# A change to a kernel

A Trainium2 kernel in Tile for eight cores. Each change is traced through the code before it is run; then its result is given, and at the end why.

## The inputs

From the reference program:

~~~python
kernel_name = 'mk_flamingo_gated_d1_seqx_r4_717db2'
~~~

The reference program's inputs, by name, type and shape, before any split over the cores:

~~~text
x: bfloat16 [4, 1024, 256]
ctx_1024: bfloat16 [4, 64, 256]
g_xattn: bfloat16 [1]
g_ffn: bfloat16 [1]
L0_xattn_w_qs: bfloat16 [16, 256, 64]
L0_xattn_w_ks: bfloat16 [16, 256, 64]
L0_xattn_w_vs: bfloat16 [16, 256, 64]
L0_xattn_w_proj: bfloat16 [256, 1024]
L0_xattn_b_proj: bfloat16 [256]
L0_ffn_gate_w: bfloat16 [8, 256]
L0_ffn_w1: bfloat16 [8, 256, 1024]
L0_ffn_w2: bfloat16 [8, 1024, 256]
~~~

## The kernel

This version passes the check below.

~~~python
from concourse import bass, mybir
from concourse.libnrt import ArmIdentity
from concourse.replica_groups import get_dma_mask_from_physical
F32 = mybir.dt.float32
F16 = mybir.dt.float16
BF16 = mybir.dt.bfloat16
ACT = mybir.ActivationFunctionType
ALU = mybir.AluOpType
AX = mybir.AxisListType
PS = bass.MemoryType.PSUM
I32 = mybir.dt.int32
U32 = mybir.dt.uint32
NT = 4
CAP = 96
def input_shard_spec():
    return {
        "x": (("core_a", "core_b"), "hbm", None),
        "ctx_1024": (("core_a", "core_b"), None, None),
    }
def kernel(tc, ins, outs):
    nc = tc.nc
    x, ctx = ins["x"], ins["ctx_1024"]
    wq, wk, wv = ins["L0_xattn_w_qs"], ins["L0_xattn_w_ks"], ins["L0_xattn_w_vs"]
    wp, bp = ins["L0_xattn_w_proj"], ins["L0_xattn_b_proj"]
    gw, w1, w2 = ins["L0_ffn_gate_w"], ins["L0_ffn_w1"], ins["L0_ffn_w2"]
    out = outs[0]
    with (
        tc.tile_pool(name="const", bufs=1) as cp,
        tc.tile_pool(name="act", bufs=1) as ap,
        tc.tile_pool(name="work", bufs=2) as wp_,
        tc.tile_pool(name="moe", bufs=2) as mo,
        tc.tile_pool(name="psum", bufs=1, space=PS, reuse_waits="tile") as ps,
    ):
        at_scope = tc.tile_pool(name="attn", bufs=1)
        at = at_scope.__enter__()
        def bank(shape, dtype, name, tag):
            return ps.tile(shape, dtype, name=name, tag=tag, bufs={"a": 2, "b": 2, "c": 1, "v": 2, "r": 1}[tag])
        def after(inst, earlier):
            tc.add_manual_dep(inst.ins, earlier.ins.name, mybir.DependencyInfo(mybir.DependencyClass.NoSync, mybir.DependencyReason.DATA),
                              reason="issue order")
        nc.scalar.preload_act_table_set("natural_log_exp_and_others")
        xs = cp.tile([128, NT, 256], BF16, name="xs")
        xv = x[:, :, :].rearrange("b (p t) d -> (b p) t d", t=NT)
        nc.sync.dma_start(out=xs[:, 0:2], in_=xv[:, 0:2])
        nc.scalar.dma_start(out=xs[:, 2:4], in_=xv[:, 2:4])
        cs = at.tile([64, 256], BF16, name="cs")
        nc.scalar.dma_start(out=cs[:], in_=ctx[:, :, :].rearrange("b m d -> (b m) d"))
        gx = cp.tile([128, 2], BF16, name="gx")
        nc.gpsimd.dma_start(out=gx[:, 0:1], in_=ins["g_xattn"][:].rearrange("(o d) -> o d", o=1).broadcast_to([128, 1]))
        nc.gpsimd.dma_start(out=gx[:, 1:2], in_=ins["g_ffn"][:].rearrange("(o d) -> o d", o=1).broadcast_to([128, 1]))
        wq_s = at.tile([128, 2, 1024], BF16, name="wq_s")
        wk_s = at.tile([128, 2, 1024], BF16, name="wk_s")
        for i in range(2):
            for d, w in ((wq_s, wq), (wk_s, wk)):
                for c in range(2):
                    nc.sync.dma_start(out=d[:, c, i * 512:(i + 1) * 512].rearrange("p (h k) -> p h k", k=64),
                                      in_=w[i * 8:(i + 1) * 8, c * 128:(c + 1) * 128, :].rearrange("h p k -> p h k"))
        wv_s = at.tile([128, 2, 16, 64], BF16, name="wv_s")
        for c in range(2):
            nc.sync.dma_start(out=wv_s[:, c], in_=wv[:, c * 128:(c + 1) * 128, :].rearrange("h p k -> p h k"))
        wpT = at.tile([128, 8, 256], BF16, name="wpT")
        nc.sync.dma_start(out=wpT[:], in_=wp[:, :], transpose=True)
        w1_s = cp.tile([128, 8, 2, 1024], BF16, name="w1_s")
        w2_s = cp.tile([128, 8, 8, 256], BF16, name="w2_s")
        for e in range(8):
            nc.sync.dma_start(out=w1_s[:, e], in_=w1[e, :, :].rearrange("(c p) f -> p c f", p=128))
            nc.sync.dma_start(out=w2_s[:, e], in_=w2[e, :, :].rearrange("(j p) d -> p j d", p=128))
        warm = cp.tile([128, 512], BF16, name="warm")
        nc.vector.memset(warm[:], 0.0)
        idf = cp.tile([128, 128], F16, name="idf")
        nc.gpsimd.memset(idf[:], 0.0)
        nc.gpsimd.affine_select(out=idf[:], in_=idf[:], compare_op=ALU.not_equal, fill=1.0,
                                base=0, pattern=[[-1, 128]], channel_multiplier=1)
        idb = cp.tile([128, 128], BF16, name="idb")
        nc.gpsimd.tensor_copy(idb[:], idf[:])
        epst = cp.tile([128, 1], F32, name="epst")
        nc.vector.memset(epst[:], 1e-5)
        kbd = at.tile([128, 8, 128], F16, name="kbd")
        nc.vector.memset(kbd[:], 0.0)
        vbd = at.tile([128, 8, 128], F16, name="vbd")
        nc.vector.memset(vbd[:], 0.0)
        mx = at.tile([128, NT, 128], BF16, name="mx")
        nc.vector.memset(mx[:], 0.0)
        bp_s = at.tile([128, 256], BF16, name="bp_s")
        nc.gpsimd.dma_start(out=bp_s[:], in_=bp[:].rearrange("(o d) -> o d", o=1).broadcast_to([128, 256]))
        gw_s = cp.tile([8, 256], BF16, name="gw_s")
        nc.gpsimd.dma_start(out=gw_s[:], in_=gw[:, :])
        nind = at.tile([128, 8, 2, 64], BF16, name="nind")
        nc.gpsimd.memset(nind[:], 0.0)
        nc.gpsimd.affine_select(out=nind[:], in_=nind[:], compare_op=ALU.not_equal, fill=-1.0,
                                base=0, pattern=[[-2, 8], [-1, 2], [0, 64]], channel_multiplier=1)
        ones_bd = cp.tile([128, 128], F16, name="ones_bd")
        nc.gpsimd.memset(ones_bd[:], 0.0)
        nc.gpsimd.memset(ones_bd[0:64, 0:64], 1.0)
        nc.gpsimd.memset(ones_bd[64:128, 64:128], 1.0)
        ones_f = cp.tile([128, 128], F16, name="ones_f")
        nc.gpsimd.memset(ones_f[:], 1.0)
        ust = cp.tile([128, 128], F16, name="ust")
        nc.gpsimd.affine_select(out=ust[:], in_=ones_f[:], compare_op=ALU.is_gt, fill=0.0,
                                base=0, pattern=[[1, 128]], channel_multiplier=-1)
        io_i = cp.tile([128, CAP], I32, name="io_i")
        nc.gpsimd.iota(io_i[:], pattern=[[1, CAP]], base=1, channel_multiplier=0)
        io1 = cp.tile([128, CAP], F16, name="io1")
        nc.gpsimd.tensor_copy(io1[:], io_i[:])
        ip_i = cp.tile([128, 1], I32, name="ip_i")
        nc.gpsimd.iota(ip_i[:], pattern=[[0, 1]], base=1, channel_multiplier=1)
        sid = cp.tile([128, 1], F32, name="sid")
        nc.gpsimd.tensor_copy(sid[:], ip_i[:])
        ie_i = cp.tile([128, 2, 2, 8], I32, name="ie_i")
        nc.gpsimd.iota(ie_i[:], pattern=[[0, 2], [0, 2], [1, 8]], base=0, channel_multiplier=0)
        ioe = cp.tile([128, 2, 2, 8], F32, name="ioe")
        nc.gpsimd.tensor_copy(ioe[:], ie_i[:])
        eo_i = cp.tile([128, 2, 8], I32, name="eo_i")
        nc.gpsimd.iota(eo_i[:], pattern=[[0, 2], [CAP, 8]], base=-1, channel_multiplier=0)
        eoff = cp.tile([128, 2, 8], F32, name="eoff")
        nc.gpsimd.tensor_copy(eoff[:], eo_i[:])
        mhalf = cp.tile([128, 2], F32, name="mhalf")
        nc.gpsimd.memset(mhalf[:], -0.5)
        mone = cp.tile([128, 2], F32, name="mone")
        nc.gpsimd.memset(mone[:], -1.0)
        euler = cp.tile([128, 2], F32, name="euler")
        nc.gpsimd.memset(euler[:], 2.718281828459045)
        xn = at.tile([128, NT, 256], F16, name="xn")
        st1 = ap.tile([128, NT, 6], F32, name="st1")
        mv1 = ap.tile([128, NT, 2], F32, name="mv1")
        rs1 = ap.tile([128, NT], F32, name="rs1")
        def act_rstd(mv, rs, g):
            sl = slice(2 * g, 2 * g + 2)
            lv = wp_.tile([128, 2], F32, name="lv")
            nc.scalar.activation(lv[:], mv[:, sl, 1], ACT.Ln, bias=epst[:])
            nc.scalar.activation(rs[:, sl], lv[:], ACT.Exp, scale=-0.5)
        for g in range(2):
            for t in (2 * g, 2 * g + 1):
                nc.vector.bn_stats(st1[:, t, :], xs[:, t, :])
                nc.vector.bn_aggr(mv1[:, t, :], st1[:, t, :])
            act_rstd(mv1, rs1, g)
            for t in (2 * g, 2 * g + 1):
                nc.vector.tensor_scalar(xn[:, t, :], xs[:, t, :], mv1[:, t, 0:1], rs1[:, t:t + 1],
                                        op0=ALU.subtract, op1=ALU.mult)
        tga = cp.tile([128, 2], F32, name="tga")
        nc.vector.tensor_scalar(tga[:], gx[:], 30.0, None, op0=ALU.min)
        nc.scalar.activation(tga[:], tga[:], ACT.Exp, scale=2.0)
        nc.vector.tensor_scalar(tga[:], tga[:], 1.0, None, op0=ALU.add)
        nc.vector.reciprocal(tga[:], tga[:])
        tg = cp.tile([128, 2], F32, name="tg")
        nc.vector.tensor_scalar(tg[:], tga[:], -2.0, 1.0, op0=ALU.mult, op1=ALU.add)
        bg = at.tile([128, 256], F32, name="bg")
        nc.gpsimd.tensor_scalar(bg[:], bp_s[:], tg[:, 0:1], None, op0=ALU.mult)
        xsb = at.tile([128, NT, 256], F32, name="xsb")
        for t in range(NT):
            nc.gpsimd.tensor_tensor(xsb[:, t, :], xs[:, t, :], bg[:], op=ALU.add)
        xnT = at.tile([128, 2, 512], F16, name="xnT")
        ctT = at.tile([128, 2, 128], BF16, name="ctT")
        gT = cp.tile([128, 2, 8], F16, name="gT")
        qT = at.tile([128, 8, 512], F16, name="qT")
        mxT = at.tile([128, 512], BF16, name="mxT")
        ao = at.tile([128, 8, 512], F16, name="ao")
        x1 = ap.tile([128, NT, 256], F16, name="x1")
        xn2 = ap.tile([128, NT, 256], F16, name="xn2")
        st2 = ap.tile([128, NT, 6], F32, name="st2")
        mv2 = ap.tile([128, NT, 2], F32, name="mv2")
        rs2 = ap.tile([128, NT], F32, name="rs2")
        lg = ap.tile([128, NT, 8], F32, name="lg")
        v8 = ap.tile([128, NT, 8], F32, name="v8")
        ix8 = ap.tile([128, NT, 8], U32, name="ix8")
        mk = ap.tile([128, NT, 2, 8], F32, name="mk")
        mskp = ap.tile([128, 2, 3, 8], F16, name="mskp")
        nc.gpsimd.memset(mskp[:], 0.0)
        cw = ap.tile([128, NT, 8], F32, name="cw")
        sidx = ap.tile([128, 2, 2], I32, name="sidx")
        swt = ap.tile([128, 2, 2], F32, name="swt")
        cnt = ap.tile([128, 2, 8], F32, name="cnt")
        rk = ap.tile([128, NT, 8], F32, name="rk")
        def transpose_xn(g):
            px = bank([128, 2, 256], F16, "px", "rv"[g])
            for c in range(2):
                for t in range(2):
                    nc.tensor.transpose(px[:, c, t * 128:(t + 1) * 128], xn[:, 2 * g + t, c * 128:(c + 1) * 128], idf[:])
            (nc.scalar.copy if g else nc.vector.tensor_copy)(xnT[:, :, g * 256:(g + 1) * 256], px[:])
        def keys(hf):
            pk = bank([128, 4, 64], F32, "pk", "c")
            for j in range(4):
                for c in range(2):
                    nc.tensor.matmul(pk[:, j, :], wk_s[:, c, (hf * 4 + j) * 128:(hf * 4 + j + 1) * 128], ctT[:, c, 0:64],
                                     start=(c == 0), stop=(c == 1))
            copy = nc.scalar.copy if hf else nc.vector.tensor_copy
            copy(kbd[0:64, hf * 4:hf * 4 + 4, 0:64], pk[0:64])
            copy(kbd[64:128, hf * 4:hf * 4 + 4, 64:128], pk[64:128])
        def queries(g, j0, eng=None, tag="v"):
            if True:
                pq = bank([128, 2, 256], F32, "pq", tag)
                for j in range(2):
                    for c in range(2):
                        nc.tensor.matmul(pq[:, j, :], wq_s[:, c, (j0 + j) * 128:(j0 + j + 1) * 128],
                                         xnT[:, c, g * 256:(g + 1) * 256], start=(c == 0), stop=(c == 1))
                (eng.tensor_copy if eng else nc.scalar.copy)(qT[:, j0:j0 + 2, g * 256:(g + 1) * 256], pq[:])
        s1s, pms = {}, {}
        def s1_pe(hf, t, tag="a"):
            s1 = s1s[hf, t] = bank([128, 4, 128], F32, "s1", tag)
            for j in range(4):
                nc.tensor.matmul(s1[:, j, :], qT[:, hf * 4 + j, t * 128:(t + 1) * 128], kbd[:, hf * 4 + j, :],
                                 start=True, stop=True)
        def max_dve(hf, t):
            nc.vector.tensor_reduce(mx[:, t, hf * 8:hf * 8 + 8], s1s[hf, t][:].rearrange("p j (h m) -> p (j h) m", h=2),
                                    axis=AX.X, op=ALU.max)
        def mx_pe(g):
            pm = pms[g] = bank([128, 2, 128], BF16, "pm", "a")
            for t in range(2):
                nc.tensor.transpose(pm[:, t, :], mx[:, 2 * g + t, :], idb[:])
        def mx_dve(g):
            nc.vector.tensor_copy(mxT[:, g * 256:(g + 1) * 256], pms[g][:].rearrange("p t m -> p (t m)"))
        exps, avs, lns, rcs, qss = {}, {}, {}, {}, {}
        def s2_pe(g, j0):
            tk = slice(g * 256, (g + 1) * 256)
            s2 = exps[g, j0] = bank([128, 2, 256], F32, "s2", "b")
            for j in range(2):
                nc.tensor.matmul(s2[:, j, :], kbd[:, j0 + j, :], qT[:, j0 + j, tk], start=(j == 0), stop=False,
                                 skip_group_check=True)
        def s2_max_pe(g, j0):
            for j in range(2):
                nc.tensor.matmul(exps[g, j0][:, j, :], nind[:, j0 + j].rearrange("p a m -> p (a m)"),
                                 mxT[:, g * 256:(g + 1) * 256], start=False, stop=True, skip_group_check=True)
        def exp_act(g, j0):
            pT = wp_.tile([128, 2, 256], F16, name="pT", bufs=5)
            nc.scalar.activation(pT[:], exps[g, j0][:], ACT.Exp)
            exps[g, j0] = pT
        def sm_pe(g, j0, tag="c"):
            pT = exps[g, j0]
            sm = lns[g, j0] = bank([128, 2, 256], F32, "sm", tag)
            nc.tensor.matmul(sm[:].rearrange("p j m -> p (j m)"), ones_bd[:], pT[:].rearrange("p j m -> p (j m)"),
                             start=True, stop=True)
        def av_pe(g, j0):
            pT = exps[g, j0]
            av = avs[g, j0] = bank([128, 2, 256], F32, "av", "a" if j0 == 6 else "v")
            for j in range(2):
                nc.tensor.matmul(av[:, j, :], vbd[:, j0 + j, :], pT[:, j, :], start=True, stop=True)
        def ln_act(g, j0):
            ls = wp_.tile([128, 2, 256], F32, name="ls", bufs=3)
            nc.scalar.activation(ls[:], lns[g, j0][:], ACT.Ln)
            lns[g, j0] = ls
        def rc_act(g, j0):
            rc = rcs[g, j0] = wp_.tile([128, 2, 256], F16, name="rc", bufs=4)
            nc.scalar.activation(rc[:], lns[g, j0][:], ACT.Exp, scale=-1.0)
        def qs_mul(g, j0, eng):
            qs = qss[g, j0] = wp_.tile([128, 2, 256], F16, name="qs", bufs=4)
            eng.tensor_tensor(qs[:], rcs[g, j0][:], qT[:, j0:j0 + 2, g * 256:(g + 1) * 256], op=ALU.mult)
        def ao_dve(g, j0, *js):
            tk = slice(g * 256, (g + 1) * 256)
            if not js:
                nc.vector.tensor_tensor(ao[:, j0:j0 + 2, tk], avs[g, j0][:], qss[g, j0][:], op=ALU.mult)
            for j in js:
                nc.vector.tensor_tensor(ao[:, j0 + j, tk], avs[g, j0][:, j, :], qss[g, j0][:, j, :], op=ALU.mult)
        pvs = {}
        def values_pe(n, tag="v"):
            pv = pvs[n] = bank([128, 4, 2, 64], F32, "pv", tag)
            for c in range(2):
                nc.tensor.matmul(pv[:].rearrange("p a b k -> p (a b) k"), ctT[:, c, :],
                                 wv_s[:, c, n * 8:n * 8 + 8, :], start=(c == 0), stop=(c == 1))
        def values_dve(n):
            nc.vector.tensor_copy(vbd[0:64, n * 4:n * 4 + 4, 0:64], pvs[n][0:64, :, 0, :])
            nc.vector.tensor_copy(vbd[64:128, n * 4:n * 4 + 4, 64:128], pvs[n][64:128, :, 1, :])
        def values(n, tag="v"):
            values_pe(n, tag)
            values_dve(n)
        def router_weights():
            gst = cp.tile([8, 6], F32, name="gst")
            gmv = cp.tile([8, 2], F32, name="gmv")
            gc = cp.tile([8, 256], F16, name="gc")
            nc.vector.bn_stats(gst[:], gw_s[:])
            nc.vector.bn_aggr(gmv[:], gst[:])
            nc.vector.tensor_scalar(gc[:], gw_s[:], gmv[:, 0:1], None, op0=ALU.subtract)
            pg = bank([128, 2, 8], F16, "pg", "b")
            for c in range(2):
                nc.tensor.transpose(pg[:, c, :], gc[:, c * 128:(c + 1) * 128], idf[0:8, 0:8])
            nc.vector.tensor_copy(gT[:], pg[:])
        rt = {}
        def pp_pe(g, *js):
            if js[0] == 0:
                rt["pp", g] = bank([128, 2, 256], F32, "pp", "rc"[g])
            for j in js:
                for t in range(2):
                    nc.tensor.matmul(rt["pp", g][:, t, :], ao[:, j, (2 * g + t) * 128:(2 * g + t + 1) * 128], wpT[:, j, :],
                                     start=(j == 0 and t == 0), stop=(j == 7), skip_group_check=True)
        def x1_dve(g):
            for t in range(2):
                nc.vector.scalar_tensor_tensor(x1[:, 2 * g + t, :], rt["pp", g][:, t, :], tg[:, 0:1], xsb[:, 2 * g + t, :],
                                               op0=ALU.mult, op1=ALU.add)
        def stats_dve(t):
            nc.vector.bn_stats(st2[:, t, :], x1[:, t, :])
        def rstd_dve(g):
            sl = slice(2 * g, 2 * g + 2)
            for t in (2 * g, 2 * g + 1):
                nc.vector.bn_aggr(mv2[:, t, :], st2[:, t, :])
            if g:
                ve = wp_.tile([128, 2], F32, name="ve")
                nc.gpsimd.tensor_scalar(ve[:], mv2[:, sl, 1], 1e-5, None, op0=ALU.add)
                nc.gpsimd.tensor_tensor(rs2[:, sl], ve[:], mhalf[:], op=ALU.pow)
            else:
                act_rstd(mv2, rs2, g)
        def xn2_dve(g):
            for t in (2 * g, 2 * g + 1):
                nc.vector.tensor_scalar(xn2[:, t, :], x1[:, t, :], mv2[:, t, 0:1], rs2[:, t:t + 1],
                                        op0=ALU.subtract, op1=ALU.mult)
        def px2_pe(g):
            px2 = rt["px2", g] = bank([128, 2, 2, 128], F16, "px2", "r")
            for t in range(2):
                for c in range(2):
                    nc.tensor.transpose(px2[:, t, c, :], x1[:, 2 * g + t, c * 128:(c + 1) * 128], idf[:])
        def xT2_dve(g):
            xT2 = rt["xT2", g] = wp_.tile([128, 2, 2, 128], F16, name="xT2")
            nc.vector.tensor_copy(xT2[:], rt["px2", g][:])
        def pl_pe(g):
            pl = rt["pl", g] = bank([128, 2, 8], F32, "pl", "r")
            for t in range(2):
                for c in range(2):
                    nc.tensor.matmul(pl[:, t, :], rt["xT2", g][:, t, c, :], gT[:, c, :], start=(c == 0), stop=(c == 1))
        def mask_dve(g):
            pl = rt["pl", g]
            msk = mskp[:, g, 1:3, :]
            for t in range(2):
                nc.vector.max(v8[:, 2 * g + t, :], pl[:, t, :])
            for t in range(2):
                nc.vector.tensor_scalar(msk[:, t, :], pl[:, t, :], v8[:, 2 * g + t, 1:2], None, op0=ALU.is_ge)
            nc.vector.tensor_copy(lg[:, 2 * g:2 * g + 2, :], pl[:])
        def pr_pe(g):
            pr = rt["pr", g] = bank([128, 2, 8], F32, "pr", "r")
            nc.tensor.matmul(pr[:], ust[:], mskp[:, g, 1:3, :], start=True, stop=False)
            nc.tensor.matmul(pr[:], ones_f[:], mskp[:, g, 0:2, :], start=False, stop=True)
        def rk_dve(g):
            nc.vector.scalar_tensor_tensor(rk[:, 2 * g:2 * g + 2, :], rt["pr", g][:], 1.0, mskp[:, g, 1:3, :],
                                           op0=ALU.add, op1=ALU.mult)
        def longest_list(g):
            pn = bank([128, 8], F32, "pn", "r")
            for t in range(2):
                nc.tensor.matmul(pn[:], ones_f[:], mskp[:, g, 1 + t, :], start=(t == 0), stop=(t == 1))
            nc.vector.tensor_copy(cnt[:, g], pn[:])
        scr = [nc.dram_tensor(f"rw_scr{g}", [32, 128], F16) for g in range(2)]
        rwB = [None, None]
        def keep_warm(n):
            pz = bank([128, 512], F32, "pz", "b")
            for i in range(n):
                nc.tensor.matmul(pz[:], warm[:, 0:128], warm[:], start=True, stop=True)
        def choices_dve(g):
            sl = slice(2 * g, 2 * g + 2)
            for t in (2 * g, 2 * g + 1):
                nc.vector.max_index(ix8[:, t, :], v8[:, t, :], lg[:, t, :])
            ixf = wp_.tile([128, 2, 2], F32, name="ixf")
            nc.vector.tensor_copy(ixf[:], ix8[:, sl, 0:2])
            nc.vector.tensor_tensor(mk[:, sl], ioe[:], ixf[:].unsqueeze(3).broadcast_to([128, 2, 2, 8]), op=ALU.is_equal)
        tb = {}
        def weights_pool(g):
            sl = slice(2 * g, 2 * g + 2)
            dm = wp_.tile([128, 2], F32, name="dm")
            nc.gpsimd.tensor_tensor(dm[:], v8[:, sl, 1], v8[:, sl, 0], op=ALU.subtract)
            nc.gpsimd.tensor_tensor(dm[:], dm[:], rs2[:, sl], op=ALU.mult)
            ed = wp_.tile([128, 2], F32, name="ed")
            nc.gpsimd.tensor_tensor(ed[:], euler[:], dm[:], op=ALU.pow)
            wt = tb["wt", g] = wp_.tile([128, 2, 2], F32, name="wt")
            nc.gpsimd.tensor_scalar(wt[:, 0], ed[:], 1.0, None, op0=ALU.add)
            nc.gpsimd.tensor_tensor(wt[:, 0], wt[:, 0], mone[:], op=ALU.pow)
            nc.gpsimd.tensor_scalar(wt[:, 0], wt[:, 0], tg[:, 1:2], None, op0=ALU.mult)
            nc.gpsimd.tensor_tensor(wt[:, 1], wt[:, 0], ed[:], op=ALU.mult)
        def table_pool(g):
            sl = slice(2 * g, 2 * g + 2)
            wt = tb["wt", g]
            rw = tb["rw", g] = wp_.tile([128, 2, 2, 8], F16, name="rw")
            nc.gpsimd.tensor_copy(rw[:, 0], rk[:, sl, :])
            wa = wp_.tile([128, 2, 8], F32, name="wa")
            wb = wp_.tile([128, 2, 8], F32, name="wb")
            nc.gpsimd.tensor_tensor(wa[:], mk[:, sl, 0, :], wt[:, 0].unsqueeze(2).broadcast_to([128, 2, 8]), op=ALU.mult)
            nc.gpsimd.tensor_tensor(wb[:], mk[:, sl, 1, :], wt[:, 1].unsqueeze(2).broadcast_to([128, 2, 8]), op=ALU.mult)
            nc.gpsimd.tensor_tensor(cw[:, sl, :], wa[:], wb[:], op=ALU.add)
            nc.gpsimd.tensor_copy(rw[:, 1], cw[:, sl, :])
        def table_pe(g):
            pt = tb["pt", g] = bank([32, 128], F16, "pt", "r")
            nc.tensor.transpose(pt[:], tb["rw", g][:].rearrange("p a t e -> p (a t e)"), idf[:])
        def table_dve(g):
            rwT = wp_.tile([32, 128], F16, name="rwT")
            nc.vector.tensor_copy(rwT[:], tb["pt", g][:])
            nc.sync.dma_start(out=scr[g][:, :], in_=rwT[:])
            rwB[g] = mo.tile([128, 8, 2, 2, 128], F16, name="rwB")
            sv = scr[g][:, :].rearrange("(a t e) p -> e a t p", a=2, e=8)
            for e in range(8):
                for a in range(2):
                    nc.sync.dma_start(out=rwB[g][:, e, a], in_=sv[e, a].unsqueeze(0).broadcast_to([128, 2, 128]))
        y_scr = nc.dram_tensor("y_scr", [8 * CAP, 256], F16)
        def slots_pool():
            mk0, rk0 = mk[:, 0:2], rk[:, 0:2, :]
            sel = wp_.tile([128, 2, 2, 2, 8], F32, name="sel")
            sl = wp_.tile([128, 2, 2, 8], F32, name="sl")
            nc.gpsimd.tensor_scalar(sl[:, 0], rk0, float(CAP), None, op0=ALU.min)
            nc.gpsimd.tensor_tensor(sl[:, 0], sl[:, 0], eoff[:], op=ALU.add)
            nc.gpsimd.tensor_scalar(sl[:, 1], rk0, float(CAP), None, op0=ALU.is_le)
            for a in range(2):
                nc.gpsimd.tensor_tensor(sel[:, a], mk0, sl[:, a].unsqueeze(2).broadcast_to([128, 2, 2, 8]), op=ALU.mult)
            tb["sel"] = sel
        def slots_dve():
            sr = tb["sr"] = wp_.tile([128, 2, 2, 2], F32, name="sr")
            nc.vector.tensor_reduce(sr[:].rearrange("p a t k -> p (a t k)"), tb["sel"][:].rearrange("p a t k e -> p (a t k) e"),
                                    axis=AX.X, op=ALU.add)
        def slots_end_pool():
            nc.gpsimd.tensor_copy(sidx[:], tb["sr"][:, 0])
            nc.gpsimd.tensor_tensor(swt[:], tb["sr"][:, 1], tb["wt", 0][:].rearrange("p k t -> p t k"), op=ALU.mult)
        ys, yTs, Ws = {}, {}, [[], []]
        xgs, hs = {}, {}
        Ps = {}
        def P_dve(g, e):
            P = Ps[g, e] = mo.tile([128, 2, CAP], F16, name="P", bufs=6)
            for t in range(2):
                nc.vector.tensor_scalar(P[:, t, :], io1[:], rk[:, 2 * g + t, e:e + 1], None, op0=ALU.is_equal)
        def xg_pe(g, e):
            xgp = xgs[g, e] = bank([128, 2, CAP], F32, "xgp", "a")
            for c in range(2):
                for t in range(2):
                    nc.tensor.matmul(xgp[:, c, :], xn2[:, 2 * g + t, c * 128:(c + 1) * 128], Ps[g, e][:, t, :],
                                     start=(t == 0), stop=(t == 1))
        def xg_dve(g, e):
            xg = mo.tile([128, 2, CAP], F16, name="xg", bufs=3)
            nc.vector.tensor_copy(xg[:], xgs[g, e][:])
            xgs[g, e] = xg
        def dispatch(g, e):
            P_dve(g, e)
            xg_pe(g, e)
            xg_dve(g, e)
        def hidden(g, e, tags="ab"):
            xg = xgs[g, e]
            h = hs[g, e] = mo.tile([128, 8, CAP], F16, name="h", bufs=3)
            for jj in range(2):
                ph = bank([128, 4, CAP], F32, "ph", tags[jj])
                for k in range(4):
                    j = jj * 4 + k
                    for c in range(2):
                        nc.tensor.matmul(ph[:, k, :], w1_s[:, e, c, j * 128:(j + 1) * 128], xg[:, c, :],
                                         start=(c == 0), stop=(c == 1))
                nc.scalar.activation(h[:, jj * 4:jj * 4 + 4, :], ph[:], ACT.Silu)
        def project(g, e):
            pyT = bank([128, 2, CAP], F32, "pyT", "v")
            for c in range(2):
                for j in range(8):
                    nc.tensor.matmul(pyT[:, c, :], w2_s[:, e, j, c * 128:(c + 1) * 128], hs[g, e][:, j, :],
                                     start=(j == 0), stop=(j == 7))
            yT = yTs[g, e] = mo.tile([128, 2, CAP], F16, name="yT", bufs=3)
            nc.scalar.copy(yT[:], pyT[:])
        def rows(g, e):
            py = bank([128, 256], F16, "py", "v")
            for c in range(2):
                nc.tensor.transpose(py[0:CAP, c * 128:(c + 1) * 128], yTs[g, e][:, c, :], idf[:])
            keep_rows(g, e, py)
        def project_rows(g, e):
            py = bank([128, 256], F32, "py", "v")
            for j in range(8):
                rt["py"] = nc.tensor.matmul(py[0:CAP], hs[g, e][:, j, :], w2_s[:, e, j, :], start=(j == 0), stop=(j == 7))
            keep_rows(g, e, py)
        def keep_rows(g, e, py):
            y = ys[g, e] = mo.tile([128, 256], F16, name=f"y{e}")
            nc.vector.tensor_copy(y[0:CAP], py[0:CAP])
            if g == 0:
                nc.sync.dma_start(out=y_scr[e * CAP:(e + 1) * CAP, :], in_=y[0:CAP])
        def weigh(g, e):
            W = mo.tile([128, 256], F16, name=f"W{e}")
            rb = rwB[g][0:CAP, e].rearrange("s a t p -> s a (t p)")
            nc.vector.scalar_tensor_tensor(W[0:CAP], rb[:, 0], sid[0:CAP], rb[:, 1], op0=ALU.is_equal, op1=ALU.mult)
            Ws[g].append(W)
        for i in range(10):
            pz = bank([128, 512], F32, "pz", "a")
            nc.tensor.matmul(pz[:], warm[:, 0:128], warm[:], start=True, stop=True)
        transpose_xn(0)
        pc = bank([128, 2, 64], BF16, "pc", "c")
        for c in range(2):
            nc.tensor.transpose(pc[:, c, :], cs[:, c * 128:(c + 1) * 128], idb[0:64, 0:64])
        nc.vector.tensor_copy(ctT[:, :, 0:64], pc[:])
        nc.vector.tensor_copy(ctT[:, :, 64:128], pc[:])
        transpose_xn(1)
        router_weights()
        by_hand = {mybir.EngineType.PE, mybir.EngineType.Activation, mybir.EngineType.DVE, mybir.EngineType.Pool}
        with tc.manual_schedule(engines=by_hand):
            pool, dve, act = nc.gpsimd, nc.vector, nc.scalar
            queries(0, 0)
            queries(0, 2)
            keys(0)
            queries(0, 4)
            queries(0, 6)
            s1_pe(0, 0)
            s1_pe(0, 1)
            max_dve(0, 0)
            keys(1)
            max_dve(0, 1)
            queries(1, 0)
            queries(1, 2)
            s1_pe(1, 0, "b")
            s1_pe(1, 1, "b")
            max_dve(1, 0)
            max_dve(1, 1)
            queries(1, 4)
            queries(1, 6)
            mx_pe(0)
            s2_pe(0, 0)
            mx_dve(0)
            s2_pe(0, 2)
            s2_max_pe(0, 0)
            exp_act(0, 0)
            s2_max_pe(0, 2)
            exp_act(0, 2)
            s1_pe(0, 2)
            max_dve(0, 2)
            sm_pe(0, 0)
            ln_act(0, 0)
            s2_pe(0, 4)
            s2_max_pe(0, 4)
            exp_act(0, 4)
            rc_act(0, 0)
            qs_mul(0, 0, pool)
            s1_pe(0, 3)
            max_dve(0, 3)
            sm_pe(0, 2, "r")
            ln_act(0, 2)
            s2_pe(0, 6)
            s2_max_pe(0, 6)
            exp_act(0, 6)
            rc_act(0, 2)
            qs_mul(0, 2, pool)
            s1_pe(1, 2)
            max_dve(1, 2)
            s1_pe(1, 3)
            max_dve(1, 3)
            sm_pe(0, 4)
            ln_act(0, 4)
            rc_act(0, 4)
            qs_mul(0, 4, pool)
            values(0)
            values_pe(1, "a")
            mx_pe(1)
            mx_dve(1)
            values_dve(1)
            sm_pe(0, 6, "r")
            ln_act(0, 6)
            rc_act(0, 6)
            av_pe(0, 0)
            ao_dve(0, 0)
            s2_pe(1, 0)
            s2_max_pe(1, 0)
            exp_act(1, 0)
            av_pe(0, 2)
            ao_dve(0, 2)
            s2_pe(1, 2)
            s2_max_pe(1, 2)
            exp_act(1, 2)
            qs_mul(0, 6, dve)
            av_pe(0, 4)
            ao_dve(0, 4)
            av_pe(0, 6)
            ao_dve(0, 6)
            sm_pe(1, 0)
            ln_act(1, 0)
            rc_act(1, 0)
            qs_mul(1, 0, dve)
            pp_pe(0, 0, 1)
            pp_pe(0, 2, 3)
            sm_pe(1, 2, "a")
            ln_act(1, 2)
            rc_act(1, 2)
            qs_mul(1, 2, pool)
            pp_pe(0, 4, 5)
            av_pe(1, 0)
            ao_dve(1, 0)
            pp_pe(0, 6, 7)
            x1_dve(0)
            s2_pe(1, 4)
            s2_max_pe(1, 4)
            exp_act(1, 4)
            s2_pe(1, 6)
            s2_max_pe(1, 6)
            exp_act(1, 6)
            px2_pe(0)
            stats_dve(0)
            stats_dve(1)
            xT2_dve(0)
            sm_pe(1, 4, "b")
            ln_act(1, 4)
            rstd_dve(0)
            rc_act(1, 4)
            qs_mul(1, 4, pool)
            av_pe(1, 2)
            ao_dve(1, 2, 0)
            pp_pe(1, 0)
            pl_pe(0)
            mask_dve(0)
            weights_pool(0)
            sm_pe(1, 6, "b")
            ln_act(1, 6)
            rc_act(1, 6)
            qs_mul(1, 6, pool)
            av_pe(1, 4)
            pp_pe(1, 1)
            pr_pe(0)
            pp_pe(1, 2)
            keep_warm(1)
            xn2_dve(0)
            rk_dve(0)
            P_dve(0, 0)
            xg_pe(0, 0)
            P_dve(0, 1)
            xg_dve(0, 0)
            xg_pe(0, 1)
            xg_dve(0, 1)
            P_dve(0, 2)
            hidden(0, 0, "bb")
            ao_dve(1, 2, 1)
            hidden(0, 1)
            pp_pe(1, 3)
            choices_dve(0)
            slots_pool()
            av_pe(1, 6)
        of = out[:, :, :].rearrange("b l d -> (b l d)").rearrange("(r p t d) -> p t r d", r=8, p=128, t=NT)
        phys = {ArmIdentity(k, n=128).logical: ArmIdentity(k, n=128).pa for k in range(128)}
        ot = ap.tile([128, NT, 256], BF16, name="ot")
        at_scope.__exit__(None, None, None)
        with tc.tile_pool(name="tail", bufs=1, reuse_waits="tile") as tp:
            every = tp.tile([128, NT, 8, 256], BF16, name="every")
            flag = ap.tile([128, 1], I32, name="flag")
            with tc.manual_schedule(engines=by_hand):
                xg_pe(0, 2)
                P_dve(0, 3)
                ao_dve(1, 4)
                xg_dve(0, 2)
                ao_dve(1, 6)
                project(0, 0)
                slots_dve()
                slots_end_pool()
                hidden(0, 2)
                rows(0, 0)
                P_dve(0, 4)
                xg_pe(0, 3)
                longest_list(0)
                xg_dve(0, 3)
                project(0, 1)
                P_dve(0, 5)
                pp_pe(1, *range(4, 8))
                x1_dve(1)
                hidden(0, 3)
                rows(0, 1)
                xg_pe(0, 4)
                xg_dve(0, 4)
                stats_dve(2)
                stats_dve(3)
                rstd_dve(1)
                px2_pe(1)
                project(0, 2)
                xT2_dve(1)
                hidden(0, 4)
                rows(0, 2)
                P_dve(0, 6)
                xg_pe(0, 5)
                xg_dve(0, 5)
                pl_pe(1)
                mask_dve(1)
                project(0, 3)
                xn2_dve(1)
                weights_pool(1)
                hidden(0, 5)
                rows(0, 3)
                xg_pe(0, 6)
                xg_dve(0, 6)
                pr_pe(1)
                rk_dve(1)
                P_dve(0, 7)
                choices_dve(1)
                table_pool(1)
                nc.gpsimd.memset(every[:], 0.0)
                project(0, 4)
                longest_list(1)
                nc.vector.tensor_reduce(flag[:], cnt[:].rearrange("p g e -> p (g e)"), axis=AX.X, op=ALU.max)
                hidden(0, 6)
                rows(0, 4)
                xg_pe(0, 7)
                xg_dve(0, 7)
                project(0, 5)
                P_dve(1, 0)
                hidden(0, 7)
                rows(0, 5)
                P_dve(1, 1)
                xg_pe(1, 0)
                xg_dve(1, 0)
                project(0, 6)
                xg_pe(1, 1)
                xg_dve(1, 1)
                hidden(1, 0)
                rows(0, 6)
                table_pe(1)
                table_dve(1)
                project(0, 7)
            with tc.collective(replica_groups=[list(range(8))], shared_outs=[every[:]], sems=NT) as cc:
                yts = {}
                def fetch(t):
                    for k in range(2):
                        yt = yts[t, k] = tp.tile([128, 256], F16, name=f"yt{t}{k}")
                        nc.gpsimd.indirect_dma_start(out=yt[:], out_offset=None, in_=y_scr[:, :],
                                                     in_offset=bass.IndirectOffsetOnAxis(ap=sidx[:, t, k:k + 1], axis=0))
                def fetched(t):
                    ya = tp.tile([128, 256], F32, name=f"ya{t}")
                    nc.vector.scalar_tensor_tensor(ya[:], yts[t, 0][:], swt[:, t, 0:1], x1[:, t, :], op0=ALU.mult, op1=ALU.add)
                    nc.vector.scalar_tensor_tensor(ot[:, t, :], yts[t, 1][:], swt[:, t, 1:2], ya[:], op0=ALU.mult, op1=ALU.add)
                    nc.sync.dma_start(out=of[:, t, 0, :], in_=ot[:, t, :])
                def combine(t):
                    g = t // 2
                    acc = bank([128, 256], F32, "acc", "cr"[t % 2])
                    for e in range(8):
                        mm = nc.tensor.matmul(acc[:], Ws[g][e][0:CAP, (t % 2) * 128:(t % 2 + 1) * 128], ys[g, e][0:CAP],
                                         start=(e == 0), stop=(e == 7))
                        if e == 0:
                            after(mm, rt["py"])
                    summed = nc.vector.tensor_tensor(ot[:, t, :], acc[:], x1[:, t, :], op=ALU.add)
                    nc.scalar.dma_start(out=of[:, t, 0, :], in_=ot[:, t, :])
                    return summed
                def send(g):
                    for arm in tc.SwitchCoreId([mybir.EngineType.Pool], n=128):
                        rank = arm.logical % 8
                        root = arm.logical - rank
                        if rank == 0 and g == 0:
                            cc.wait_entry_barrier(synchronizes=[every[:]])
                        for t in (2 * g, 2 * g + 1):
                            if rank:
                                cc.remote_dma(every[:, t, rank, :], ot[:, t, :], remote_sem=cc.sems[t], pid=phys[root].pnc,
                                              routing_id=phys[root].rid,
                                              dma_engine_mask=get_dma_mask_from_physical(arm.pa.phys, phys[root].phys))
                            else:
                                n = sum(get_dma_mask_from_physical(phys[root + r].phys, arm.pa.phys).bit_count()
                                        for r in range(1, 8))
                                cc.wait_inc(cc.sems[t], n, acquire=[every[:, t]])
                def store(t):
                    return nc.sync.dma_start(out=of[:, t, 1:, :], in_=every[:, t, 1:, :])
                engines = mybir.ALL_ENGINES
                _, (longest,) = nc.values_load_multi_w_load_instructions(flag[0:1, 0:1], engines, min_val=0, max_val=256)
                with tc.If(longest > CAP):
                    wt0 = tb["wt", 0]
                    wab = tp.tile([128, 2, 2, 8], F32, name="wab")
                    for k in range(2):
                        nc.vector.tensor_tensor(wab[:, k], mk[:, 0:2, k, :], wt0[:, k].unsqueeze(2).broadcast_to([128, 2, 8]),
                                                op=ALU.mult)
                    nc.vector.tensor_tensor(cw[:, 0:2, :], wab[:, 0], wab[:, 1], op=ALU.add)
                    wov = tp.tile([128, NT, 8], F32, name="wov")
                    nc.vector.scalar_tensor_tensor(wov[:], rk[:], float(CAP), cw[:], op0=ALU.is_gt, op1=ALU.mult)
                    xo = tp.tile([128, 2, 512], F16, name="xo")
                    for g in range(2):
                        px = bank([128, 2, 2, 128], F16, "px", "r")
                        for t in range(2):
                            for c in range(2):
                                nc.tensor.transpose(px[:, c, t, :], xn2[:, 2 * g + t, c * 128:(c + 1) * 128], idf[:])
                        nc.vector.tensor_copy(xo[:, :, g * 256:(g + 1) * 256], px[:].rearrange("p c t m -> p c (t m)"))
                    le = tp.tile([128, 8], F32, name="le")
                    nc.vector.tensor_tensor(le[:], cnt[:, 0], cnt[:, 1], op=ALU.max)
                    over = tp.tile([128, 8], F32, name="over")
                    nc.vector.tensor_scalar(over[:], le[:], float(CAP), None, op0=ALU.is_gt)
                    n_f = tp.tile([128, 1], F32, name="n_f")
                    nc.vector.tensor_reduce(n_f[:], over[:], axis=AX.X, op=ALU.add)
                    lu = tp.tile([128, 8], F32, name="lu")
                    nc.vector.scalar_tensor_tensor(lu[:], le[:], 8.0, ioe[:, 0, 0, :], op0=ALU.mult, op1=ALU.add)
                    lv8 = tp.tile([128, 8], F32, name="lv8")
                    nc.vector.max(lv8[:], lu[:])
                    lix = tp.tile([128, 8], U32, name="lix")
                    nc.vector.max_index(lix[:], lv8[:], lu[:])
                    oi = tp.tile([128, 9], I32, name="oi")
                    nc.vector.tensor_copy(oi[:, 0:8], lix[:])
                    nc.vector.tensor_copy(oi[:, 8:9], n_f[:])
                    _, (n_over,) = nc.values_load_multi_w_load_instructions(oi[0:1, 8:9], engines, min_val=0, max_val=8)
                    with tc.For_i(0, n_over) as i:
                        _, (e,) = nc.values_load_multi_w_load_instructions(oi[0:1, bass.ds(i, 1)], engines, min_val=0, max_val=7)
                        w1e, w2e = w1_s[:, bass.ds(e, 1)], w2_s[:, bass.ds(e, 1)]
                        ho = tp.tile([128, 8, 512], F16, name="ho")
                        for j in range(8):
                            ph = bank([128, 512], F32, "pho", "cr"[j % 2])
                            for c in range(2):
                                nc.tensor.matmul(ph[:], w1e[:, 0, c, j * 128:(j + 1) * 128], xo[:, c, :],
                                                 start=(c == 0), stop=(c == 1))
                            nc.scalar.activation(ho[:, j, :], ph[:], ACT.Silu)
                        for t in range(NT):
                            py = bank([128, 256], F32, "pyo", "cr"[t % 2])
                            for j in range(8):
                                nc.tensor.matmul(py[:], ho[:, j, t * 128:(t + 1) * 128], w2e[:, 0, j, :],
                                                 start=(j == 0), stop=(j == 7))
                            nc.vector.scalar_tensor_tensor(x1[:, t, :], py[:], wov[:, t, bass.ds(e, 1)], x1[:, t, :],
                                                           op0=ALU.mult, op1=ALU.add)
                with tc.manual_schedule(engines=by_hand - {mybir.EngineType.Pool}):
                    P_dve(1, 2)
                    for e in range(1, 8):
                        hidden(1, e)
                        rows(1, e - 2) if e > 1 else rows(0, 7)
                        if e < 7:
                            xg_pe(1, e + 1)
                            xg_dve(1, e + 1)
                        if e == 1:
                            P_dve(1, 3)
                            P_dve(1, 4)
                        if e == 2:
                            P_dve(1, 6)
                            P_dve(1, 7)
                        if e == 1:
                            fetch(0)
                            fetch(1)
                        if e == 3:
                            weigh(1, 0)
                        if e in (4, 5):
                            fetched(e - 4)
                        if e == 6:
                            weigh(1, 2)
                            weigh(1, 3)
                            weigh(1, 4)
                        if e == 7:
                            weigh(1, 6)
                        project(1, e - 1)
                        if e == 1:
                            P_dve(1, 5)
                        if e == 4:
                            weigh(1, 1)
                        if e == 5:
                            send(0)
                        if e == 6:
                            weigh(1, 5)
                        if e == 7:
                            weigh(1, 7)
                    project_rows(1, 7)
                    rows(1, 6)
                store(0)
                store(1)
                combine(2)
                last = combine(3)
                send(1)
                tc.add_manual_dep(store(2).ins, last.ins.name, mybir.DependencyInfo(mybir.DependencyClass.Sync, mybir.DependencyReason.DATA),
                                  reason="sends before stores")
                store(3)
~~~

## The check

Each version is built for the chip and then run in the instruction-level simulator with its race detector on. The run must end, and the outputs must be finite and agree with the reference within bounds. A version can fail by a data race, a semaphore race, a deadlock, NaN or inf, wrong values, a read of memory that it has not written, or a refusal by the build. The simulator fills memory that was never written with NaN and refuses most reads of bytes that still belong to an earlier tile. Tile gives a tile its slot at its first write; tiles of one tag take their slots in the order in which the code first writes them, while other ready work may be reordered; a deadlock over slots is found when the kernel is built.

## Change 1, to the kernel above

~~~diff
--- before.py
+++ after.py
@@ -244,6 +244,8 @@
         def qs_mul(g, j0, eng):
             qs = qss[g, j0] = wp_.tile([128, 2, 256], F16, name="qs", bufs=4)
             eng.tensor_tensor(qs[:], rcs[g, j0][:], qT[:, j0:j0 + 2, g * 256:(g + 1) * 256], op=ALU.mult)
+        def ao_pool(g, j0):
+            nc.gpsimd.tensor_tensor(ao[:, j0:j0 + 2, g * 256:(g + 1) * 256], avs[g, j0][:], qss[g, j0][:], op=ALU.mult)
         def ao_dve(g, j0, *js):
             tk = slice(g * 256, (g + 1) * 256)
             if not js:
@@ -560,8 +562,8 @@
             ln_act(1, 2)
             rc_act(1, 2)
             qs_mul(1, 2, pool)
+            av_pe(1, 0)
             pp_pe(0, 4, 5)
-            av_pe(1, 0)
             ao_dve(1, 0)
             pp_pe(0, 6, 7)
             x1_dve(0)
@@ -581,7 +583,7 @@
             rc_act(1, 4)
             qs_mul(1, 4, pool)
             av_pe(1, 2)
-            ao_dve(1, 2, 0)
+            ao_pool(1, 2)
             pp_pe(1, 0)
             pl_pe(0)
             mask_dve(0)
@@ -593,8 +595,7 @@
             av_pe(1, 4)
             pp_pe(1, 1)
             pr_pe(0)
-            pp_pe(1, 2)
-            keep_warm(1)
+            pp_pe(1, 2, 3)
             xn2_dve(0)
             rk_dve(0)
             P_dve(0, 0)
@@ -605,9 +606,7 @@
             xg_dve(0, 1)
             P_dve(0, 2)
             hidden(0, 0, "bb")
-            ao_dve(1, 2, 1)
             hidden(0, 1)
-            pp_pe(1, 3)
             choices_dve(0)
             slots_pool()
             av_pe(1, 6)
~~~

### Trace

1. The diff, hunk by hunk.
 - Hunk 1 adds `ao_pool(g, j0)`: one `nc.gpsimd.tensor_tensor` writing `ao[:, j0:j0+2, g*256:(g+1)*256]` (SBUF, F16) from `avs[g, j0][:]` and `qss[g, j0][:]`.
 - Hunk 2 moves `av_pe(1, 0)` ahead of `pp_pe(0, 4, 5)`; tag "v" in PSUM, both on TensorE.
 - Hunk 3 replaces `ao_dve(1, 2, 0)` by `ao_pool(1, 2)`; Pool instead of VectorE, both j columns at once.
 - Hunk 4 merges `pp_pe(1, 2)` and the later `pp_pe(1, 3)` into `pp_pe(1, 2, 3)` and drops `keep_warm(1)`, a tag "b" bank.
 - Hunk 5 drops `ao_dve(1, 2, 1)` and the later `pp_pe(1, 3)`.

2. Operands of the new instruction. `avs[1, 2]` is set in `av_pe`: `av = avs[g, j0] = bank([128, 2, 256], F32, "av", "a" if j0 == 6 else "v")`. `bank` calls `ps.tile`, and `ps` is opened with `space=PS`, where `PS = bass.MemoryType.PSUM`. Is there any rebinding of `avs[1, 2]` to an SBUF copy before the call, as `exps[g, j0] = pT` does for exps and `lns[g, j0] = ls` for lns? The only store to `avs` is in `av_pe`. So in0 of the Pool instruction is a PSUM tile of 128 x 2 x 256 fp32, 2 KiB per partition, one bank.

3. Legality on that engine. The Trainium skill's page on PSUM states that GpSimd can neither read nor write PSUM, and that any GpSimd operation with a PSUM operand fails the compiler back end's verifier ("GPSIMD Instructions cannot access PSUM"). The call names `nc.gpsimd` explicitly, so no engine selection can reroute it to VectorE. The other Pool work in the passing code reads SBUF only: `qs_mul(..., pool)` reads `rcs` and `qT`, `weights_pool` reads `v8`, `rs2` and `tg`, `table_pool` reads `rk`, `mk` and `cw`. The call `ao_pool(1, 2)` is reached unconditionally during tracing, inside the first `manual_schedule`. This one operand breaks a hardware rule at build time.

4. Hunk 2: do the "v" slots still rotate? Two buffers. Before: `av_pe(0, 0)`, `(0, 2)`, `(0, 4)` take v, and `(0, 6)` takes "a"; `av_pe(1, 0)` follows as the next v tile. Its slot was last held by `avs[0, 2]`, read by `ao_dve(0, 2)`, written earlier in the VectorE order. The input `vbd` is complete after `values_dve(1)`, and `exps[1, 0]` is set by `exp_act(1, 0)`. `pp_pe(0, 4, 5)` touches tag r and neither of these. The move closes without a cycle.

5. Hunk 4: would `pp_pe(1, 2, 3)` read unwritten `ao`? It reads `ao[:, 2]` and `ao[:, 3]` for tokens 256 to 511. `ao_pool(1, 2)` names both j, `ao[:, 2:4, 256:512]`, and precedes it in program order. In the old code j=3 came from `ao_dve(1, 2, 1)`, now removed, with the `pp_pe(1, 3)` that needed it. Coverage of j 0 to 7 for g=1 is 0; 1; 2, 3; then 4 to 7 in the tail, each once. The start flag occurs only at j=0, t=0. Nothing is lost.

6. Dropped `keep_warm(1)`: its bank `pz` is read by nobody. Tag "b" has two buffers; the following "b" tiles are the two of `hidden(0, 0, "bb")`, whose predecessors are `sm(1, 4)` and `sm(1, 6)`, read by `ln_act(1, 4)` and `ln_act(1, 6)`, both earlier on ScalarE. The two `ph` tiles therefore wait only on earlier reads.

7. Pool queue: `ao_pool(1, 2)` sits after `qs_mul(1, 4, pool)` and before `weights_pool(0)`. Its inputs come from `av_pe(1, 2)` and `qs_mul(1, 2, pool)`, both earlier, so no wait circle forms. `av_pe(1, 4)` and `av_pe(1, 6)` need at most the v slot of `avs[1, 0]`, which `ao_dve(1, 0)` releases, and an "a" slot.

8. Weighing: steps 4 to 7 leave no ordering fault. Step 3 is certain on every schedule and is met before any simulation: the Pool engine is handed a PSUM operand. The forecast is a refusal by the build, on the first input of `ao_pool`.

Verdict before the run: the build refuses it (chance of passing: 2 in 100).

### Result

The version was refused by the build.

~~~text
ValueError: I-621 (InstTensorTensor): ins[0], tensor 'av_618', is in PSUM, which the Pool engine (nc.gpsimd) cannot read or write, and the compiler refuses it. Issue this instruction on nc.vector or nc.scalar, or give it a tensor in SBUF
~~~

## Why change 1 failed

Another version passed the same check. Against the failing version:

~~~diff
--- before.py
+++ after.py
@@ -244,8 +244,6 @@
         def qs_mul(g, j0, eng):
             qs = qss[g, j0] = wp_.tile([128, 2, 256], F16, name="qs", bufs=4)
             eng.tensor_tensor(qs[:], rcs[g, j0][:], qT[:, j0:j0 + 2, g * 256:(g + 1) * 256], op=ALU.mult)
-        def ao_pool(g, j0):
-            nc.gpsimd.tensor_tensor(ao[:, j0:j0 + 2, g * 256:(g + 1) * 256], avs[g, j0][:], qss[g, j0][:], op=ALU.mult)
         def ao_dve(g, j0, *js):
             tk = slice(g * 256, (g + 1) * 256)
             if not js:
@@ -583,9 +581,9 @@
             rc_act(1, 4)
             qs_mul(1, 4, pool)
             av_pe(1, 2)
-            ao_pool(1, 2)
+            ao_dve(1, 2, 0)
+            pl_pe(0)
             pp_pe(1, 0)
-            pl_pe(0)
             mask_dve(0)
             weights_pool(0)
             sm_pe(1, 6, "b")
@@ -593,9 +591,9 @@
             rc_act(1, 6)
             qs_mul(1, 6, pool)
             av_pe(1, 4)
+            pr_pe(0)
             pp_pe(1, 1)
-            pr_pe(0)
-            pp_pe(1, 2, 3)
+            pp_pe(1, 2)
             xn2_dve(0)
             rk_dve(0)
             P_dve(0, 0)
@@ -606,7 +604,9 @@
             xg_dve(0, 1)
             P_dve(0, 2)
             hidden(0, 0, "bb")
+            ao_dve(1, 2, 1)
             hidden(0, 1)
+            pp_pe(1, 3)
             choices_dve(0)
             slots_pool()
             av_pe(1, 6)
~~~

The added `ao_pool` issues `nc.gpsimd.tensor_tensor(ao[:, j0:j0 + 2, ...], avs[g, j0][:], qss[g, j0][:], op=ALU.mult)`. Its first input, `avs[1, 2]`, is set only in `av_pe`, as `bank([128, 2, 256], F32, "av", "a" if j0 == 6 else "v")`, and `bank` draws from `ps`, the pool opened with `space=PS`, that is PSUM. Nothing rebinds it to an SBUF copy. The call `ao_pool(1, 2)` is unconditional, so the build meets a Pool instruction with a PSUM operand. The message names exactly this: an `InstTensorTensor` whose `ins[0]`, tensor 'av_618', is in PSUM.

The deciding rule is in the message and in the Trainium skill's PSUM page: GpSimd has no access to PSUM. The call names its engine outright, so there is no choice of another one.

The repair deletes `ao_pool` and puts back `ao_dve(1, 2, 0)` and, later, `ao_dve(1, 2, 1)`. Both run on VectorE, which may read PSUM, and take one tensor input from it, with `qss` in SBUF. This cures the fault. `pp_pe(1, 3)` returns behind the second multiply, since column j=3 is again written there. In the starting kernel the same product was safe because `ao_dve` issued it on `nc.vector`.

On a chip. The build refuses this version, so no program exists and nothing reaches a chip.

The trace in hindsight. Step 3 decided it, on the operand placement found in step 2: a bank of 2 x 256 fp32 values, 2 KiB per partition, handed to `nc.gpsimd`. The message names the same instruction kind and the same first input. The refusal itself says nothing about steps 4 to 7. The passing version keeps the earlier `av_pe(1, 0)` and the removal of `keep_warm(1)`, which settles for the simulator that those two edits are harmless in that version. The order in steps 5 and 7 with `ao_pool` in it was not run.

To carry over. When a change moves an elementwise instruction to `nc.gpsimd`, trace each operand to the pool that allocates it: a matmul result still in PSUM cannot be one of them.
